# A change to a kernel

A Trainium2 kernel in raw Bass. Each change is traced through the code before it is run; then its result is given, and at the end why.

## The inputs

The reference program's inputs, by name, type and shape:

~~~text
x: float32 [64, 64, 288]
cond_1152: float32 [64, 288]
L0_cond_w_qkv: float32 [288, 864]
L0_cond_b_qkv: float32 [864]
L0_cond_w_proj: float32 [288, 288]
L0_cond_b_proj: float32 [288]
L0_cond_w_fc1: float32 [288, 1152]
L0_cond_b_fc1: float32 [1152]
L0_cond_w_fc2: float32 [1152, 288]
L0_cond_b_fc2: float32 [288]
L0_cond_w_ada: float32 [288, 1728]
L0_cond_b_ada: float32 [1728]
L1_cond_w_adaln: float32 [288, 1728]
L1_cond_b_adaln: float32 [1728]
L1_cond_w_qkv: float32 [288, 864]
L1_cond_b_qkv: float32 [864]
L1_cond_w_proj: float32 [288, 288]
L1_cond_b_proj: float32 [288]
L1_cond_w_gate: float32 [288, 4]
L1_cond_w1: float32 [4, 288, 1152]
L1_cond_b1: float32 [4, 1152]
L1_cond_w2: float32 [4, 1152, 288]
L1_cond_b2: float32 [4, 288]
~~~

## The kernel

This version passes the check below. Parts that the changes do not touch are left out, as marked.

~~~python
import concourse.bass as bass
from concourse import mybir
from contextlib import ExitStack
F32 = mybir.dt.float32
F32R = mybir.dt.float32r
ALU = mybir.AluOpType
ACT = mybir.ActivationFunctionType
AX = mybir.AxisListType
P = 128
NSEQ, SEQ, D = 64, 64, 288
HEADS = 16
HD = D // HEADS
HID = 4 * D
EXPERTS = 4
TILES = NSEQ * SEQ // P
BLK = 2 * P
NB = NSEQ * SEQ // BLK
MCH = HID // P
EPS = 1e-6
LAYERS = 2
PASSES_MLP = 1 + EXPERTS
# ... lines 22 to 28 stand in the diff
DEPTH = ST_GATE
def build(nc, x, cond, w_qkv, b_qkv, w_proj, b_proj, w_up, b_up, w_down, b_down, w_ada, b_ada,
          w_gate, out):
    ctx = ExitStack()
    with ctx:
        def sb(name, shape, dt=F32):
            return ctx.enter_context(nc.sbuf_tensor(name, shape, dt))
        def sem(name):
            return ctx.enter_context(nc.semaphore(name))
        X = sb("X", [P, TILES, D])
        HT = sb("HT", [P, 3, TILES * P])
        hs = [sb(f"hs{i}", [P, 5, BLK], F32R) for i in range(2)]
        ident = sb("ident", [P, P])
# ... lines 42 to 47 stand in the diff
        bqk = [sb(f"bqk{l}", [P, 6]) for l in range(LAYERS)]
        bv = sb("bv", [P, LAYERS, 3])
        bdown_bc = [sb(f"bdown_bc{i}", [P, D]) for i in range(2)]
        bup = [sb(f"bup{i}", [P, MCH]) for i in range(2)]
        logits = sb("logits", [P, TILES, EXPERTS])
        cw = sb("cw", [P, TILES, EXPERTS])
        wg = sb("wg", [P, 3, EXPERTS])
# ... lines 55 to 65 left out
            def take(self, name, shape, dt=F32):
                n = 4
                for k in shape[1:]:
                    n *= k
                t = nc.alloc_sbuf_tensor_at(name, shape, dt, offset=self.at)
                self.at += (n + 31) // 32 * 32
                assert self.at <= top, (name, self.at, top)
                return t
        ctx.enter_context(nc.sbuf_tensor("fence", [P, (top - base) // 4 - 64], F32))
# ... lines 75 to 82 left out
        w1 = [w1a, w1b]
        w1raw = [Region(at_w1b).take("w1a_raw", [P, 5, HID]), Region(base).take("w1b_raw", [P, 5, HID])]
        wrawC = r.take("wrawC", [P, HID])
# ... lines 86 to 93 stand in the diff
        r = Region(base)
        kbd = r.take("kbd", [P, HEADS, BLK])
        qT = [r.take(f"qT{i}", [P, 3, BLK]) for i in range(2)]
        assert r.at <= base + W1_BYTES
        r = Region(base + W1_BYTES)
# ... lines 99 to 105 stand in the diff
        u01 = r.take("u01", [P, 3, P])
# ... lines 107 to 128 stand in the diff
        gemm = [ctx.enter_context(nc.psum_tensor(f"gemm{i}", [P, 512], F32)) for i in range(2)]
# ... lines 130 to 150 stand in the diff
        ot_mm, ot_sb, os_hi, os_lo, pj_mm, y_bias, y_gate, x_attn = map(sem, (
            "ot_mm", "ot_sb", "os_hi", "os_lo", "pj_mm", "y_bias", "y_gate", "x_attn"))
        lg_mm, lg_sb = map(sem, ("lg_mm", "lg_sb"))
# ... lines 154 to 157 left out
        def seven(pe, dst, stationary, moving, w_first):
            for n, (ws, xs, rows) in enumerate(PAIRS):
                a, b = (ws, xs) if w_first else (xs, ws)
                mm = pe.matmul(dst, stationary(a, rows), moving(b, rows),
                               start=(n == 0), stop=(n == len(PAIRS) - 1))
            return mm
# ... lines 164 to 169 left out
        for ph in range(7):
# ... lines 171 to 183 left out
        SLICES = 3
        SPLIT = 2 * SLICES
        SCOLS = HID // SLICES
        def split_w1_hi(act, ph, c):
            w5, cs = w1[ph % 2], slice(c * SCOLS, (c + 1) * SCOLS)
            if c == 0:
                act.wait_ge(w1_in, W1_IN[ph + 1])
            act.activation(w5[:, 0:2, cs], w1raw[ph % 2][:, 2:4, cs], ACT.Copy).then_inc(w_hi, 1)
            act.activation(w5[0:3 * TAIL, 4, cs], wrawC[0:3 * TAIL, cs], ACT.Copy).then_inc(w_hi, 1)
        def split_w1_lo(dve, ph, c):
            w5, cs = w1[ph % 2], slice(c * SCOLS, (c + 1) * SCOLS)
            if c == 0:
                dve.wait_ge(w1_in, W1_IN[ph + 1])
            dve.wait_ge(w_hi, SPLIT * ph + 2 * c + 1)
            dve.tensor_tensor(w5[:, 2:4, cs], w1raw[ph % 2][:, 2:4, cs], w5[:, 0:2, cs].bitcast(F32),
                              ALU.subtract).then_inc(w_lo, 1)
            dve.wait_ge(w_hi, SPLIT * ph + 2 * c + 2)
            low = w5[2 * TAIL:3 * TAIL, 4, cs]
# ... lines 202 to 232 stand in the diff
                pool.memset(head_mask[:, :], 1.0).then_inc(const_done, 1)
                pool.memset(bv[:, :, :], 0.0).then_inc(const_done, 1)
                pool.memset(mhalf[:, :], -0.5).then_inc(const_done, 1)
# ... lines 236 to 239 left out
                for h0, h1 in GROUPS:
# ... lines 241 to 245 left out
                    pool.affine_select(out=part, in_=part, compare_op=ALU.is_ge, fill=0.0,
                                       base=HD - 1, pattern=[[HD, h1 - h0]], channel_multiplier=-1).then_inc(const_done, 1)
                    n += 1
            @block.scalar
# ... lines 250 to 271 stand in the diff
                pe.wait_ge(silu_done, 1)
                for s, (c0, c1) in enumerate(((0, P), (P, 2 * P), (2 * P, D))):
                    mm = pe.transpose(scores[0:c1 - c0, s * NSEQ:(s + 1) * NSEQ], scond[:, c0:c1], ident[0:NSEQ, 0:NSEQ])
# ... lines 275 to 326 stand in the diff
            return ap.rearrange("p (s q k) -> p s q k", s=3, q=2)
        def seq_mod(l, v, b, t):
            return mods[l][:, v, :, bass.ds(4 * b + 2 * t, 2)].unsqueeze(3).to_broadcast([P, 3, 2, SEQ])
# ... lines 330 to 334 left out
        def attention(l):
# ... lines 336 to 341 left out
            def steps(eng, body, after={}):
                for s in range(DEPTH):
                    body(s // 2, s % 2, [0 <= s - k for k in range(nstage)])
                    if s in after:
                        after[s]()
                with eng.Fori(DEPTH // 2, NB // 2) as h:
                    for par in range(2):
                        body(h, par, [True] * nstage)
                for s in range(NB, NB + DEPTH):
                    body(s // 2, s % 2, [s - k < NB for k in range(nstage)])
                    if s in after:
                        after[s]()
            def blk(h, par, k):
                return 2 * h + (par - k), (par - k) % 2
# ... lines 356 to 364 left out
                        return
# ... lines 366 to 372 stand in the diff
                        for par in range(2):
# ... lines 374 to 381 left out
                def _(pool):
# ... lines 383 to 398 left out
                    def body(h, par, live):
# ... lines 400 to 416 left out
                        if live[ST_PROJ]:
                            b, _ = blk(h, par, ST_PROJ)
                            for t in range(2):
                                ts = slice(t * P, (t + 1) * P)
                                pool.wait_ge(os_hi, 4 * L + 4 * b + 2 * t + 2)
                                pool.tensor_tensor(os5[:, 2:4, ts], oT[t][:, 0:2, :],
                                                   os5[:, 0:2, ts].bitcast(F32), ALU.subtract).then_inc(os_lo, 1)
                                pool.wait_ge(os_lo, 4 * L + 4 * b + 2 * t + 1)
# ... lines 425 to 431 stand in the diff
                                pool.wait_ge(y_bias, 2 * L + 2 * b + t + 1)
                                pool.tensor_tensor(y[t][:, :], y[t][:, :], gate_bc[i][:, t, :], ALU.mult).then_inc(y_gate, 1)
                                pool.wait_ge(y_gate, 2 * L + 2 * b + t + 1)
                                pool.tensor_tensor(tile(b, t), tile(b, t), y[t][:, :], ALU.add).then_inc(x_attn, 1)
                        if live[ST_LN2]:
                            shift(1, blk(h, par, ST_LN2)[0])
# ... lines 438 to 443 stand in the diff
                            b, _ = blk(h, par, ST_PV)
# ... lines 445 to 450 left out
                        if live[ST_QK]:
                            b, i = blk(h, par, ST_QK)
                            ge(act, v_mm, 2 * L + 2 * (b - 2) + 2)
                            for t in range(2):
# ... lines 455 to 457 left out
                                act.activation(hs[i][0:3 * TAIL, 4, ts], u[0][t][0:3 * TAIL, 2, :], ACT.Copy).then_inc(h_hi, 1)
                        def exps(t):
                            b, _ = blk(h, par, ST_SCORE)
# ... lines 461 to 473 stand in the diff
                        if live[ST_PROJ]:
                            b, _ = blk(h, par, ST_PROJ)
# ... lines 476 to 481 left out
                        if live[ST_GATE]:
                            b, _ = blk(h, par, ST_GATE)
                            for t in range(2):
                                act.wait_ge(ln_v[1], 2 * L + 2 * b + t + 1)
                                act.activation(HT[:, :, bass.ds(b * BLK + t * P, P)], u[1][t][:, :, :], ACT.Copy).then_inc(ht_done, 1)
# ... lines 487 to 502 stand in the diff
                                vals = gemm[t][:, 0:D].rearrange("p (h o d) -> p h o d", o=2, d=HD)
                                for half in range(2):
                                    for odd in range(2):
                                        act.activation(
# ... lines 507 to 522 stand in the diff
                            rows = P if s < 2 else 3 * TAIL
                            dve.tensor_scalar(bvB[0:rows, s, :], onesr[0:rows, :], bv[0:rows, l, s:s + 1], None, ALU.mult).then_inc(bv_done, 1)
# ... lines 525 to 573 left out
                    def body(h, par, live):
# ... lines 575 to 589 left out
                        if live[ST_PV]:
                            b, _ = blk(h, par, ST_PV)
                            for t in range(2):
# ... lines 593 to 600 left out
                                dve.tensor_copy(o[t][:, D:XCOLS].rearrange("p (r c) -> p r c", r=REP - 1),
# ... lines 602 to 614 stand in the diff
                                dve.wait_ge(lg_mm, 2 * b + t + 1)
                                dve.tensor_copy(logits[:, bass.ds(2 * b + t, 1), :].rearrange("p o e -> p (o e)"),
# ... lines 617 to 625 left out
                        if live[ST_LN2]:
                            ln_scale(1, blk(h, par, ST_LN2)[0])
# ... lines 628 to 642 stand in the diff
                            mm = pe.matmul(tbank[0][:, 0:D], bvB[0:rows, s, :], w5[0:rows, ws, 3 * D:HID].bitcast(F32),
# ... lines 644 to 647 left out
                    def transposes(src, dst):
                        for s in range(3):
                            mm = pe.transpose(dst[:, s * P:(s + 1) * P], src[:, s * P:(s + 1) * P], ident[:, :])
                        return mm
                    def score(h, par, t):
# ... lines 653 to 660 stand in the diff
                                mm = pe.matmul(scores[half * SEQ:(half + 1) * SEQ, h0 * SEQ:h1 * SEQ],
                                               qT[i][0:M, g, js], kbd[0:M, h0:h1, js], start=True, stop=True)
# ... lines 663 to 673 left out
                    def body(h, par, live):
# ... lines 675 to 688 left out
                        if live[ST_PV]:
                            b, i = blk(h, par, ST_PV)
                            pe.wait_ge(v_sb, 8 * L + 8 * b + 8)
                            for t in range(2):
# ... lines 693 to 699 left out
                                mm.then_inc(pv_mm, 1)
# ... lines 701 to 714 stand in the diff
                                pe.wait_ge(ln_v[1], 2 * L + 2 * b + t + 1)
# ... lines 716 to 719 left out
                                mm.then_inc(lg_mm, 1)
# ... lines 721 to 727 stand in the diff
                        if live[ST_PROJ]:
                            b, _ = blk(h, par, ST_PROJ)
# ... lines 730 to 742 left out
                        if live[ST_LN2]:
                            b, _ = blk(h, par, ST_LN2)
                            for t in range(2):
# ... lines 746 to 752 stand in the diff
                for g in passes:
                    body(g, 0, 0)
                    body(g, 1, 1)
                    body(g, 2, 0)
                    with eng.Fori(2, NB // 2) as h:
                        body(g, 2 * h - 1, 1)
                        body(g, 2 * h, 0)
                    body(g, NB - 1, 1)
# ... lines 761 to 770 left out
            with nc.Block() as block:
# ... lines 772 to 807 left out
                def _(pool):
                    for g in passes:
                        N = NB * g
# ... lines 811 to 817 left out
                def _(act):
                    def split(g, b, i):
                        N = NB * g
                        ge(act, f1_mm, MCH * N + MCH * (b - 1))
                        cols = bass.ds(b * BLK, BLK)
# ... lines 823 to 832 stand in the diff
                            act.wait_ge(f1_mm, n + 1)
                            ge(act, g_lo, n - 2)
# ... lines 835 to 847 left out
                def _(dve):
                    def split(g, b, i):
                        N = NB * g
# ... lines 851 to 872 left out
                    def body(g, b, i):
                        first = isinstance(b, int) and b == 0
                        for m in range(MCH):
# ... lines 876 to 887 left out
                            if splits_next(g, b, m):
# ... lines 889 to 895 stand in the diff
                                split(*behind(g, b), 1 - i)
                    steps(dve, body)
                    evacuate(passes[-1], NB - 1, 1)
                @block.tensor
                def _(pe):
# ... lines 901 to 908 left out
                    def down(g, b, i, m):
                        N = NB * g
# ... lines 911 to 935 left out
        def routing(dve, m):
            def link(op):
# ... lines 938 to 964 stand in the diff
        mlp(list(range(1, PASSES_MLP)))
# ... lines 966 to 981 left out
    w1 = given("w1", L1_cond_w1)
# ... lines 983 to 1005 left out
~~~

## The check

Each version is built for the chip and then run in the instruction-level simulator with its race detector on. The run must end, and the outputs must be finite and agree with the reference within bounds. A version can fail by a data race, a semaphore race, a deadlock, NaN or inf, wrong values, a read of memory that it has not written, or a refusal by the build. The simulator fills memory that was never written with NaN and refuses most reads of bytes that still belong to an earlier tile. The race detector takes semaphore waits and drains, with what follows from them, as order. Queue order serves between TensorE's matmuls and transposes, except in the row-tile case below; on another engine it does not order a compute instruction's write after an earlier compute instruction's read, whatever the distance. It also counts as data races, when nothing orders them, two engines on one PSUM bank and 32-partition quadrant, reads included; two matmuls from different row tiles of one tiling mode into one bank and quadrant; and two Pool instructions in which different Q7 cores both read or both write the same 16 partitions, the cores being counted from each operand's start partition. A wait on an engine's compute instruction covers its earlier compute instructions. Most reads of SBUF or PSUM bytes last written under another tensor's name are refused, padding included.

## Change 1, to the kernel above

~~~diff
--- before.py
+++ after.py
@@ -22,7 +22,15 @@
 TAIL = D - 2 * P
 REP = P // TAIL
 XCOLS = 3 * P
-GROUPS = [(0, 6), (6, 11), (11, 16)]
+GROUPS = [(0, 7), (7, 14), (14, 16)]
+KEYS2 = 64
+M2 = KEYS2 + (GROUPS[2][1] - GROUPS[2][0]) * HD
+K_, Q_ = 1, 0
+QK_ITEMS = [[(K_, 0, 0)], [(K_, 1, 0)], [(Q_, 0, 0)], [(Q_, 1, 0)], [(K_, 2, KEYS2), (Q_, 2, 0)]]
+QK_SB = [0, 1, 2, 3, 4, 6]
+KBD_DVE = [(0, 7), (7, 8)]
+KBD_POOL = (8, 11)
+KBD_ACT = list(range(11, HEADS))
 PAIRS = [(0, 0, P), (1, 1, P), (0, 2, P), (1, 3, P), (2, 0, P), (3, 1, P), (4, 4, 3 * TAIL)]
 VW = HD + 1
 ST_LN1, ST_QK, ST_SCORE, ST_PV, ST_PROJ, ST_LN2, ST_GATE = range(7)
@@ -42,6 +50,7 @@
         mods = [sb(f"mods{l}", [P, 4, 3, NSEQ]) for l in range(LAYERS)]
         head_mask = sb("head_mask", [P, HEADS])
         mhalf = sb("mhalf", [P, 2])
+        warm = sb("warm", [P, 2])
         gate_bc = [sb(f"gate_bc{i}", [P, 2, D]) for i in range(2)]
         y = [sb(f"y{t}", [P, D]) for t in range(2)]
         bproj_bc = [sb(f"bproj_bc{l}", [P, D]) for l in range(LAYERS)]
@@ -86,8 +95,9 @@
         gel = [r.take(f"gel{i}", [P, BLK]) for i in range(3)]
         gelu_hi = [r.take(f"gelu_hi{i}", [P, BLK], F32R) for i in range(3)]
         gelu_lo = [r.take(f"gelu_lo{i}", [P, BLK], F32R) for i in range(3)]
-        rank = r.take("rank", [P, EXPERTS, TILES])
-        cmp = r.take("cmp", [P, TILES])
+        rank = r.take("rank", [P, TILES, EXPERTS])
+        cmp = r.take("cmp", [P, TILES, EXPERTS])
+        ncmp = r.take("ncmp", [P, TILES])
         lmax = r.take("lmax", [P, TILES])
         esel = r.take("esel", [P, TILES, EXPERTS])
         esum = r.take("esum", [P, TILES])
@@ -99,7 +109,7 @@
         kT = r.take("kT", [P, 3, BLK])
         vbd = [r.take(f"vbd{i}", [P, 4, HEADS // 2, 2 * VW]) for i in range(2)]
         os5 = r.take("os5", [P, 5, BLK], F32R)
-        u00 = r.take("u00", [P, 3, P])
+        wqk2 = r.take("wqk2", [P, 5, M2], F32R)
         assert r.at <= base + W1_BYTES + 2 * WDN_BYTES
         r = Region(base + W1_BYTES + 2 * WDN_BYTES)
         prob = [r.take(f"prob{t}", [P, HEADS, SEQ]) for t in range(2)]
@@ -107,22 +117,23 @@
         assert r.at <= at_w1b
         r = Region(at_rest)
         probT = [r.take(f"probT{t}", [P, 8 * P]) for t in range(2)]
-        u = [[u00, u01], [r.take(f"u1{t}", [P, 3, P]) for t in range(2)]]
+        u = [[r.take("u00", [P, 3, P]), u01], [r.take(f"u1{t}", [P, 3, P]) for t in range(2)]]
         o = [r.take(f"o{t}", [P, XCOLS]) for t in range(2)]
         oT = [r.take(f"oT{t}", [P, 3, P]) for t in range(2)]
         r = Region(r.at - 2 * 4 * 3 * P)
         bvB = r.take("bvB", [P, 3, P])
         onesr = r.take("onesr", [P, P])
         r = Region(base)
-        wada = [r.take(f"wada{l}", [P, 3, 6 * D]) for l in range(LAYERS)]
+        wada0 = r.take("wada0", [P, 3, 6 * D])
         cnd = r.take("cnd", [NSEQ, D])
         scond = r.take("scond", [NSEQ, D])
         scT = r.take("scT", [P, 3, NSEQ])
         assert r.at <= at_w1b
-        ada = [HT[0:NSEQ, 0, 6 * D * l:6 * D * (l + 1)] for l in range(LAYERS)]
-        adaC = [HT[0:NSEQ, 1, 4 * P * l:4 * P * (l + 1)].rearrange("b (v r c) -> b v r c", v=4, r=REP)
+        free = HT[:, :, :].rearrange("p s n -> p (s n)")
+        wada = [wada0, free[:, 0:3 * 6 * D].rearrange("p (s n) -> p s n", s=3)]
+        ada = [free[0:NSEQ, (18 + 6 * l) * D:(24 + 6 * l) * D] for l in range(LAYERS)]
+        adaC = [free[0:NSEQ, 30 * D + 4 * P * l:30 * D + 4 * P * (l + 1)].rearrange("b (v r c) -> b v r c", v=4, r=REP)
                 for l in range(LAYERS)]
-        bada = [HT[0:NSEQ, 2, 6 * D * l:6 * D * (l + 1)] for l in range(LAYERS)]
         gates_d = nc.dram_tensor("gates_d", (LAYERS, 2, NSEQ, D), F32).ap()
         scores = ctx.enter_context(nc.psum_tensor("scores", [P, 1024], F32))
         probT_ps = ctx.enter_context(nc.psum_tensor("probT_ps", [P, 1024], F32))
@@ -130,21 +141,23 @@
         tbank = [ctx.enter_context(nc.psum_tensor(f"tbank{i}", [P, 512], F32)) for i in range(2)]
         up_ps = [scores[:, 0:BLK], scores[:, 512:512 + BLK], probT_ps[:, 0:BLK]]
         down_ps = [[gemm[0], gemm[1]], [tbank[0], tbank[1]]]
-        x_first, x_rest, cond_in, small_in, gates_out = map(sem, (
-            "x_first", "x_rest", "cond_in", "small_in", "gates_out"))
+        x_first, x_rest, cond_in = map(sem, ("x_first", "x_rest", "cond_in"))
+        small_in = [sem(f"small_in{l}") for l in range(LAYERS)]
+        bias_in = [sem(f"bias_in{i}") for i in range(2)]
+        gates_out = [sem(f"gates_out{l}") for l in range(LAYERS)]
         wada_in = [sem(f"wada_in{l}") for l in range(LAYERS)]
-        w1_in, wdn_in, bias_in, out_done = map(sem, ("w1_in", "wdn_in", "bias_in", "out_done"))
+        w1_in, wdn_in, out_done = map(sem, ("w1_in", "wdn_in", "out_done"))
         gate_in = [sem(f"gate_in{i}") for i in range(2)]
         const_done, silu_done, silu_mm, silu_sb = map(sem, ("const_done", "silu_done", "silu_mm", "silu_sb"))
         ada_mm, ada_sb, adaC_sb, mods_mm, mods_sb = map(sem, ("ada_mm", "ada_sb", "adaC_sb", "mods_mm", "mods_sb"))
-        w_hi, w_lo, wd_hi, wd_lo, bv_done, bv_mm, bp_done, vbd_init = map(sem, (
-            "w_hi", "w_lo", "wd_hi", "wd_lo", "bv_done", "bv_mm", "bp_done", "vbd_init"))
+        w_hi, w_lo, wd_hi, wd_lo, w2_done, bv_done, bv_mm, bp_done, vbd_init = map(sem, (
+            "w_hi", "w_lo", "wd_hi", "wd_lo", "w2_done", "bv_done", "bv_mm", "bp_done", "vbd_init"))
         ln_stats, ln_mv, ln_ve, ln_rstd, ln_xn, ln_T, ln_u, ln_v = (
             [sem(f"{n}{k}") for k in range(2)] for n in (
                 "ln_stats", "ln_mv", "ln_ve", "ln_rstd", "ln_xn", "ln_T", "ln_u", "ln_v"))
         h_hi, h_lo, ht_done = map(sem, ("h_hi", "h_lo", "ht_done"))
-        qk_mm, qk_sb, v_mm, v_sb, kbd_done, kbd_act = map(sem, (
-            "qk_mm", "qk_sb", "v_mm", "v_sb", "kbd_done", "kbd_act"))
+        qk_mm, qk_sb, v_mm, v_sb, kbd_done, kbd_act, kbd_pool = map(sem, (
+            "qk_mm", "qk_sb", "v_mm", "v_sb", "kbd_done", "kbd_act", "kbd_pool"))
         s_mm, s_max, s_sub, s_exp = map(sem, ("s_mm", "s_max", "s_sub", "s_exp"))
         pt_mm, pt_sb, pv_mm, o_rec, o_norm, o_full = map(sem, (
             "pt_mm", "pt_sb", "pv_mm", "o_rec", "o_norm", "o_full"))
@@ -202,31 +215,75 @@
             dve.tensor_tensor(low, wrawC[2 * TAIL:3 * TAIL, cs], low.bitcast(F32), ALU.subtract).then_inc(w_lo, 1)
         def load_mlp_bias(sp, g):
             sp.dma_start(bup[g % 2][:, :], b_up[g].rearrange("(m p) -> p m", p=P),
-                         allow_slow_non_contiguous=True).then_inc(bias_in, 16)
-            sp.dma_start(bdown_bc[g % 2][:, :], b_down[g].unsqueeze(0).to_broadcast([P, D])).then_inc(bias_in, 16)
+                         allow_slow_non_contiguous=True).then_inc(bias_in[g % 2], 16)
+            sp.dma_start(bdown_bc[g % 2][:, :], b_down[g].unsqueeze(0).to_broadcast([P, D])).then_inc(bias_in[g % 2], 16)
         NADA = 6 * D // 4
-        ada_ps = [gemm[0], gemm[1], tbank[0], tbank[1]]
-        SMALL = 2 + LAYERS * (6 + 4 + 1)
+        ada_ps = [[gemm[0], gemm[1], tbank[0], tbank[1]],
+                  [probT_ps[:, 0:512], probT_ps[:, 512:1024], scores[:, 512:1024], scores[:, 0:512]]]
+        mods_ps = [gemm, tbank]
+        SMALL = 6 + 4 + 1
+        def load_ada(sp, l):
+            sp.dma_start(wada[l][:, 0:2, :], w_ada[l][0:2 * P, :].rearrange("(s p) n -> p s n", p=P)).then_inc(wada_in[l], 16)
+            sp.dma_start(wada[l][0:TAIL, 2, :], w_ada[l][2 * P:D, :]).then_inc(wada_in[l], 16)
+            sp.dma_start(ada[l], b_ada[l].unsqueeze(0).to_broadcast([NSEQ, 6 * D])).then_inc(wada_in[l], 16)
+        def load_x(sp, q, done):
+            sp.dma_start(X[:, 8 * q:8 * q + 8, :],
+                         x[1024 * q:1024 * q + 1024, :].rearrange("(t p) c -> p t c", p=P)).then_inc(done, 16)
+        def store_gates(sp, l):
+            sp.wait_ge(ada_sb, 4 * l + 4)
+            for q in range(2):
+                c0 = (2 + 3 * q) * D
+                sp.dma_start(gates_d[l, q], ada[l][:, c0:c0 + D]).then_inc(gates_out[l], 16)
+        def ada_product(pe, l, j):
+            if j == 0:
+                pe.wait_ge(wada_in[l], 48)
+            for k, rows in enumerate((P, P, TAIL)):
+                mm = pe.matmul(ada_ps[l][j][0:NSEQ, 0:NADA], scT[0:rows, k, :], wada[l][0:rows, k, j * NADA:(j + 1) * NADA],
+                               start=(k == 0), stop=(k == 2))
+            mm.then_inc(ada_mm, 1)
+        def ada_bias(dve, l, j):
+            cs = slice(j * NADA, (j + 1) * NADA)
+            if j == 0:
+                dve.wait_ge(wada_in[l], 48)
+            dve.wait_ge(ada_mm, 4 * l + j + 1)
+            dve.tensor_tensor(ada[l][:, cs], ada_ps[l][j][0:NSEQ, 0:NADA], ada[l][:, cs], ALU.add).then_inc(ada_sb, 1)
+        def repeat_tails(dve, l):
+            dve.wait_ge(ada_sb, 4 * l + 4)
+            for v, part in enumerate((0, 1, 3, 4)):
+                c0 = part * D + 2 * P
+                dve.tensor_copy(adaC[l][:, v, :, :], ada[l][:, c0:c0 + TAIL].unsqueeze(1).to_broadcast([NSEQ, REP, TAIL])).then_inc(adaC_sb, 1)
+        def mods_transposes(pe, l):
+            pe.wait_ge(ada_sb, 4 * l + 4)
+            pe.wait_ge(adaC_sb, 4 * l + 4)
+            for v, part in enumerate((0, 1, 3, 4)):
+                for s in range(3):
+                    c0 = (3 * (v % 2) + s) * NSEQ
+                    src = (ada[l][:, part * D + s * P:part * D + (s + 1) * P] if s < 2 else
+                           adaC[l][:, v, :, :].rearrange("b r c -> b (r c)"))
+                    mm = pe.transpose(mods_ps[l][v // 2][:, c0:c0 + NSEQ], src, ident[0:NSEQ, 0:NSEQ])
+                mm.then_inc(mods_mm, 1)
+        def mods_copy(dve, l):
+            for v in range(4):
+                dve.wait_ge(mods_mm, 4 * l + v // 2 * 2 + 2)
+                c0 = 3 * (v % 2) * NSEQ
+                src = mods_ps[l][v // 2][:, c0:c0 + 3 * NSEQ].rearrange("p (s b) -> p s b", s=3)
+                if v % 2:
+                    dve.tensor_scalar(mods[l][:, v, :, :], src, 1.0, None, ALU.add).then_inc(mods_sb, 1)
+                else:
+                    dve.tensor_copy(mods[l][:, v, :, :], src).then_inc(mods_sb, 1)
         with nc.Block() as block:
             @block.sync
             def _(sp):
                 sp.dma_start(cnd[:, :], cond).then_inc(cond_in, 16)
-                for l in range(LAYERS):
-                    sp.dma_start(wada[l][:, 0:2, :], w_ada[l][0:2 * P, :].rearrange("(s p) n -> p s n", p=P)).then_inc(wada_in[l], 16)
-                    sp.dma_start(wada[l][0:TAIL, 2, :], w_ada[l][2 * P:D, :]).then_inc(wada_in[l], 16)
-                    sp.dma_start(bada[l], b_ada[l].unsqueeze(0).to_broadcast([NSEQ, 6 * D])).then_inc(wada_in[l], 16)
+                load_ada(sp, 0)
+                load_ada(sp, 1)
                 load_w1(sp, 0)
                 load_w1C(sp, 0)
-                for q in range(4):
-                    sp.dma_start(X[:, 8 * q:8 * q + 8, :],
-                                 x[1024 * q:1024 * q + 1024, :].rearrange("(t p) c -> p t c", p=P)).then_inc(x_rest if q else x_first, 16)
+                load_x(sp, 0, x_first)
+                for q in range(1, 4):
+                    load_x(sp, q, x_rest)
                 for l in range(LAYERS):
-                    sp.wait_ge(ada_sb, 4 * l + 4)
-                    for q in range(2):
-                        c0 = (2 + 3 * q) * D
-                        sp.dma_start(gates_d[l, q], ada[l][:, c0:c0 + D]).then_inc(gates_out, 16)
-                sp.wait_ge(small_in, 16 * SMALL)
-                sp.wait_ge(bias_in, 64)
+                    store_gates(sp, l)
             @block.gpsimd
             def _(pool):
                 pool.memset(ident[:, :], 0.0).then_inc(const_done, 1)
@@ -250,22 +307,23 @@
             def _(act):
                 act.wait_ge(cond_in, 16)
                 act.activation(scond[:, :], cnd[:, :], ACT.Silu).then_inc(silu_done, 1)
+                for c in range(SLICES):
+                    split_w1_hi(act, 0, c)
                 act.wait_ge(const_done, 4)
-                act.dma_start(wg[:, 0:2, :], w_gate[0:2 * P, :].rearrange("(s p) n -> p s n", p=P)).then_inc(small_in, 16)
-                act.dma_start(wg[0:TAIL, 2, :], w_gate[2 * P:D, :]).then_inc(small_in, 16)
                 for l in range(LAYERS):
                     for g, (h0, h1) in enumerate(GROUPS):
                         for q in range(2):
-                            act.dma_start(bqk[l][0:(h1 - h0) * HD, 3 * (1 - q) + g:3 * (1 - q) + g + 1],
-                                           b_qkv[l][q * D + h0 * HD:q * D + h1 * HD].unsqueeze(1)).then_inc(small_in, 16)
+                            p0 = KEYS2 if q == K_ and g == 2 else 0
+                            act.dma_start(bqk[l][p0:p0 + (h1 - h0) * HD, 3 * q + g:3 * q + g + 1],
+                                           b_qkv[l][q * D + h0 * HD:q * D + h1 * HD].unsqueeze(1)).then_inc(small_in[l], 16)
                     for s, p0, rows in ((0, 0, P), (1, 0, P), (2, 0, TAIL), (2, 2 * TAIL, TAIL)):
                         c0 = 2 * D + s * P
-                        act.dma_start(bv[p0:p0 + rows, l, s:s + 1], b_qkv[l][c0:c0 + rows].unsqueeze(1)).then_inc(small_in, 16)
-                    act.dma_start(bproj_bc[l][:, :], b_proj[l].unsqueeze(0).to_broadcast([P, D])).then_inc(small_in, 16)
+                        act.dma_start(bv[p0:p0 + rows, l, s:s + 1], b_qkv[l][c0:c0 + rows].unsqueeze(1)).then_inc(small_in[l], 16)
+                    act.dma_start(bproj_bc[l][:, :], b_proj[l].unsqueeze(0).to_broadcast([P, D])).then_inc(small_in[l], 16)
+                act.dma_start(wg[:, 0:2, :], w_gate[0:2 * P, :].rearrange("(s p) n -> p s n", p=P)).then_inc(small_in[1], 16)
+                act.dma_start(wg[0:TAIL, 2, :], w_gate[2 * P:D, :]).then_inc(small_in[1], 16)
                 load_mlp_bias(act, 0)
                 load_mlp_bias(act, 1)
-                for c in range(SLICES):
-                    split_w1_hi(act, 0, c)
             @block.tensor
             def _(pe):
                 pe.wait_ge(const_done, 11)
@@ -275,52 +333,33 @@
                 mm.then_inc(silu_mm, 1)
                 pe.wait_ge(silu_sb, 1)
                 for l in range(LAYERS):
-                    pe.wait_ge(wada_in[l], 48)
                     for j in range(4):
-                        if l:
-                            pe.wait_ge(ada_sb, j + 1)
-                        for k, rows in enumerate((P, P, TAIL)):
-                            mm = pe.matmul(ada_ps[j][0:NSEQ, 0:NADA], scT[0:rows, k, :], wada[l][0:rows, k, j * NADA:(j + 1) * NADA],
-                                           start=(k == 0), stop=(k == 2))
-                        mm.then_inc(ada_mm, 1)
-                    pe.wait_ge(adaC_sb, 4 * l + 4)
-                    for v, part in enumerate((0, 1, 3, 4)):
-                        if l and v % 2 == 0:
-                            pe.wait_ge(mods_sb, 2 + v)
-                        for s in range(3):
-                            c0 = (v // 2) * 512 + (3 * (v % 2) + s) * NSEQ
-                            src = (ada[l][:, part * D + s * P:part * D + (s + 1) * P] if s < 2 else
-                                   adaC[l][:, v, :, :].rearrange("b r c -> b (r c)"))
-                            mm = pe.transpose(scores[:, c0:c0 + NSEQ], src, ident[0:NSEQ, 0:NSEQ])
-                        mm.then_inc(mods_mm, 1)
+                        ada_product(pe, l, j)
+                for l in range(LAYERS):
+                    mods_transposes(pe, l)
             @block.vector
             def _(dve):
                 dve.wait_ge(silu_mm, 1)
                 dve.tensor_copy(scT[:, 0:2, :], scores[:, 0:2 * NSEQ].rearrange("p (s b) -> p s b", s=2))
                 dve.tensor_copy(scT[0:TAIL, 2, :], scores[0:TAIL, 2 * NSEQ:3 * NSEQ]).then_inc(silu_sb, 1)
                 for l in range(LAYERS):
-                    dve.wait_ge(wada_in[l], 48)
                     for j in range(4):
-                        cs = slice(j * NADA, (j + 1) * NADA)
-                        dve.wait_ge(ada_mm, 4 * l + j + 1)
-                        dve.tensor_tensor(ada[l][:, cs], ada_ps[j][0:NSEQ, 0:NADA], bada[l][:, cs], ALU.add).then_inc(ada_sb, 1)
-                    dve.wait_ge(ada_sb, 4 * l + 4)
-                    for v, part in enumerate((0, 1, 3, 4)):
-                        c0 = part * D + 2 * P
-                        dve.tensor_copy(adaC[l][:, v, :, :], ada[l][:, c0:c0 + TAIL].unsqueeze(1).to_broadcast([NSEQ, REP, TAIL])).then_inc(adaC_sb, 1)
-                    for v in range(4):
-                        dve.wait_ge(mods_mm, 4 * l + v // 2 * 2 + 2)
-                        c0 = (v // 2) * 512 + 3 * (v % 2) * NSEQ
-                        src = scores[:, c0:c0 + 3 * NSEQ].rearrange("p (s b) -> p s b", s=3)
-                        if v % 2:
-                            dve.tensor_scalar(mods[l][:, v, :, :], src, 1.0, None, ALU.add).then_inc(mods_sb, 1)
-                        else:
-                            dve.tensor_copy(mods[l][:, v, :, :], src).then_inc(mods_sb, 1)
+                        ada_bias(dve, l, j)
+                    repeat_tails(dve, l)
+                for l in range(LAYERS):
+                    mods_copy(dve, l)
                 for c in range(SLICES):
                     split_w1_lo(dve, 0, c)
         def ge(eng, s, value):
             if not isinstance(value, int) or value > 0:
                 eng.wait_ge(s, value)
+        def group_of(head):
+            return next(g for g, (h0, h1) in enumerate(GROUPS) if h0 <= head < h1)
+        def mask_heads(eng, h0, h1):
+            g = group_of(h0)
+            M, nh = (GROUPS[g][1] - GROUPS[g][0]) * HD, h1 - h0
+            return eng.tensor_tensor(kbd[0:M, h0:h1, :], kT[0:M, g, :].unsqueeze(1).to_broadcast([M, nh, BLK]),
+                                     head_mask[0:M, h0:h1].unsqueeze(2).to_broadcast([M, nh, BLK]), ALU.mult)
         def tile(b, t):
             return X[:, bass.ds(2 * b + t, 1), :].rearrange("p o c -> p (o c)")
         def slots(ap):
@@ -366,7 +405,7 @@
             with nc.Block() as block:
                 @block.sync
                 def _(sp):
-                    sp.wait_ge(gates_out, 32 * LAYERS)
+                    sp.wait_ge(gates_out[l], 32)
                     gate_load(sp, l, 0, 0, 0)
                     gate_load(sp, l, 0, 1, 1)
                     with sp.Fori(1, NB // 2) as h:
@@ -425,7 +464,13 @@
                                 pool.tensor_tensor(os5[TAIL:2 * TAIL, 4, ts], oT[t][TAIL:2 * TAIL, 2, :],
                                                    os5[TAIL:2 * TAIL, 4, ts].bitcast(F32), ALU.subtract).then_inc(os_lo, 1)
                                 pool.wait_ge(os_lo, 4 * L + 4 * b + 2 * t + 2)
-                            g, i = blk(h, par, ST_PROJ)
+                        if live[ST_QK]:
+                            b, _ = blk(h, par, ST_QK)
+                            pool.wait_ge(qk_sb, 6 * L + 6 * b + QK_SB[2])
+                            ge(pool, s_mm, 2 * L + 2 * (b - 1) + 2)
+                            mask_heads(pool, *KBD_POOL).then_inc(kbd_pool, 1)
+                        if live[ST_PROJ]:
+                            b, i = blk(h, par, ST_PROJ)
                             for t in range(2):
                                 if t == 0:
                                     pool.wait_ge(gate_in[i], 256 * ph + 32 * (h + (par - ST_PROJ) // 2) + 32)
@@ -438,6 +483,12 @@
                     steps(pool, body)
                 @block.scalar
                 def _(act):
+                    act.activation(warm[:, 0:1], mhalf[:, 0:1], ACT.Exp)
+                    c0 = GROUPS[2][0] * HD
+                    for slots_, rows in ((slice(0, 4), P), (slice(4, 5), 3 * TAIL)):
+                        act.activation(wqk2[0:rows, slots_, 0:KEYS2], w1[0][0:rows, slots_, c0:c0 + KEYS2].bitcast(F32), ACT.Copy).then_inc(w2_done, 1)
+                        act.activation(wqk2[0:rows, slots_, KEYS2:M2], w1[0][0:rows, slots_, D + c0:2 * D].bitcast(F32), ACT.Copy).then_inc(w2_done, 1)
+                    act.wait_ge(small_in[l], 16 * SMALL + 32 * l)
                     act.wait_ge(vbd_init, 6 * (l + 1))
                     def body(h, par, live):
                         if live[ST_PV]:
@@ -461,13 +512,15 @@
                             act.wait_ge(s_sub, 2 * L + 2 * b + t + 1)
                             act.activation(prob[t][:, :, :], prob[t][:, :, :], ACT.Exp, scale=float(HD) ** -0.5).then_inc(s_exp, 1)
                         def mask_keys(b, first, end):
-                            h0, h1 = GROUPS[2]
-                            M = (h1 - h0) * HD
                             if first == 0:
                                 ge(act, s_mm, 2 * L + 2 * (b - 1) + 2)
-                                act.wait_ge(qk_sb, 6 * L + 6 * b + 3)
-                            for n in range(h0 + first, h0 + end):
-                                act.activation(kbd[0:M, n, :], kT[0:M, 2, :], ACT.Copy,
+                                act.wait_ge(qk_sb, 6 * L + 6 * b + QK_SB[2])
+                            if first == 3:
+                                act.wait_ge(qk_sb, 6 * L + 6 * b + QK_SB[5])
+                            for n in KBD_ACT[first:end]:
+                                g = group_of(n)
+                                M = (GROUPS[g][1] - GROUPS[g][0]) * HD
+                                act.activation(kbd[0:M, n, :], kT[0:M, g, :], ACT.Copy,
                                                scale=head_mask[0:M, n:n + 1]).then_inc(kbd_act, 1)
                         if live[ST_SCORE]:
                             exps(0)
@@ -487,16 +540,18 @@
                         if live[ST_QK]:
                             b, i = blk(h, par, ST_QK)
                             ge(act, s_mm, 2 * L + 2 * (b - 2) + 2)
-                            for n in range(6):
-                                g = n % 3
-                                M = (GROUPS[g][1] - GROUPS[g][0]) * HD
+                            ge(act, kbd_pool, L + b)
+                            for n, item in enumerate(QK_ITEMS):
+                                act.wait_ge(qk_mm, 5 * L + 5 * b + n + 1)
                                 if n < 2:
-                                    ge(act, kbd_done, 2 * L + 2 * (b - 1) + g + 1)
-                                act.wait_ge(qk_mm, 6 * L + 6 * b + n + 1)
-                                dst = qT[i][0:M, g, :] if n >= 3 else kT[0:M, g, :]
-                                act.activation(dst, gemm[n % 2][0:M, 0:BLK], ACT.Identity, bias=bqk[l][0:M, n:n + 1]).then_inc(qk_sb, 1)
-                                if n >= 3:
-                                    mask_keys(b, n - 3, n - 2)
+                                    ge(act, kbd_done, 2 * L + 2 * (b - 1) + n + 1)
+                                for q, g, p0 in item:
+                                    M = (GROUPS[g][1] - GROUPS[g][0]) * HD
+                                    dst = (qT[i] if q == Q_ else kT)[0:M, g, :]
+                                    act.activation(dst, gemm[(n + 1) % 2][p0:p0 + M, 0:BLK], ACT.Identity,
+                                                   bias=bqk[l][p0:p0 + M, 3 * q + g:3 * q + g + 1]).then_inc(qk_sb, 1)
+                                if n in (2, 3):
+                                    mask_keys(b, n - 2, n - 1)
                             ge(act, pv_mm, 2 * L + 2 * (b - 2) + 2)
                             for t in range(2):
                                 act.wait_ge(v_mm, 2 * L + 2 * b + t + 1)
@@ -507,16 +562,22 @@
                                             vbd[i][odd * SEQ:(odd + 1) * SEQ, 2 * t + half, :, odd * VW:odd * VW + HD],
                                             vals[half * SEQ:(half + 1) * SEQ, :, odd, :], ACT.Copy).then_inc(v_sb, 1)
                         if live[ST_QK]:
-                            mask_keys(b, 3, 5)
+                            mask_keys(b, 2, 3)
+                            mask_keys(b, 3, len(KBD_ACT))
                         if live[ST_SCORE]:
                             exps(1)
                     def next_weights():
                         for c in range(SLICES):
                             split_w1_hi(act, ph + 1, c)
-                    steps(act, body, {NB + ST_PROJ - 1: next_weights})
+                    def ada_out_of_HT():
+                        if l == 0:
+                            act.wait_ge(gates_out[0], 32)
+                            act.wait_ge(gates_out[1], 32)
+                    steps(act, body, {DEPTH - 1: ada_out_of_HT, NB + ST_PROJ - 1: next_weights})
                 @block.vector
                 def _(dve):
                     def value_bias():
+                        dve.wait_ge(small_in[l], 16 * SMALL + 32 * l)
                         dve.memset(onesr[:, :], 1.0).then_inc(bv_done, 1)
                         dve.wait_ge(bv_done, 4 * l + 1)
                         for s in range(3):
@@ -602,13 +663,10 @@
                                                 o[t][:, 2 * P:D].unsqueeze(1).to_broadcast([P, REP - 1, TAIL])).then_inc(o_full, 1)
                         if live[ST_QK]:
                             b, _ = blk(h, par, ST_QK)
-                            for g, (h0, h1) in enumerate(GROUPS[:2]):
-                                M, nh = (h1 - h0) * HD, h1 - h0
-                                dve.wait_ge(qk_sb, 6 * L + 6 * b + g + 1)
+                            for g, (h0, h1) in enumerate(KBD_DVE):
+                                dve.wait_ge(qk_sb, 6 * L + 6 * b + QK_SB[g + 1])
                                 ge(dve, s_mm, 2 * L + 2 * (b - 1) + 2)
-                                dve.tensor_tensor(kbd[0:M, h0:h1, :], kT[0:M, g, :].unsqueeze(1).to_broadcast([M, nh, BLK]),
-                                                  head_mask[0:M, h0:h1].unsqueeze(2).to_broadcast([M, nh, BLK]),
-                                                  ALU.mult).then_inc(kbd_done, 1)
+                                mask_heads(dve, h0, h1).then_inc(kbd_done, 1)
                         if l and live[ST_GATE]:
                             b, _ = blk(h, par, ST_GATE)
                             for t in range(2):
@@ -628,15 +686,19 @@
                     def rest_of_x():
                         if l == 0:
                             dve.wait_ge(x_rest, 48)
-                    def next_weights():
-                        for c in range(SLICES):
-                            split_w1_lo(dve, ph + 1, c)
+                    def next_weights(c):
+                        return lambda: split_w1_lo(dve, ph + 1, c)
                     if l == 0:
                         dve.wait_ge(x_first, 16)
-                    steps(dve, body, {0: value_bias, 1: proj_bias, 3: rest_of_x, NB + ST_PROJ - 1: next_weights})
+                    value_bias()
+                    after = {1: proj_bias, 3: rest_of_x}
+                    for c in range(SLICES):
+                        after[NB + ST_PROJ - 1 + c] = next_weights(c)
+                    steps(dve, body, after)
                 @block.tensor
                 def _(pe):
                     w5 = w1[0]
+                    pe.wait_ge(w2_done, 4 * (l + 1))
                     def proj_bias():
                         pe.wait_ge(bv_done, 4 * l + 4)
                         for n, (s, ws, rows) in enumerate(((0, 0, P), (0, 2, P), (1, 1, P), (1, 3, P), (2, 4, 3 * TAIL))):
@@ -653,8 +715,9 @@
                         b, i = blk(h, par, ST_SCORE)
                         ge(pe, s_sub, 2 * L + 2 * b + t)
                         pe.wait_ge(kbd_done, 2 * L + 2 * b + 2)
-                        pe.wait_ge(kbd_act, 5 * L + 5 * b + 5)
-                        for g, h0, h1 in ((0, 0, 6), (1, 6, 8), (1, 8, 11), (2, 11, 16)):
+                        pe.wait_ge(kbd_act, len(KBD_ACT) * (L + b + 1))
+                        pe.wait_ge(kbd_pool, L + b + 1)
+                        for g, h0, h1 in ((0, 0, 7), (1, 7, 8), (1, 8, 14), (2, 14, 16)):
                             M = (GROUPS[g][1] - GROUPS[g][0]) * HD
                             for half in range(2):
                                 js = slice((2 * t + half) * SEQ, (2 * t + half + 1) * SEQ)
@@ -701,14 +764,19 @@
                         if live[ST_QK]:
                             b, i = blk(h, par, ST_QK)
                             pe.wait_ge(h_lo, 4 * L + 4 * b + 4)
-                            for n in range(6):
-                                h0, h1 = GROUPS[n % 3]
-                                M = (h1 - h0) * HD
-                                c0 = (1 - n // 3) * D + h0 * HD
+                            for n, item in enumerate(QK_ITEMS):
                                 if n >= 2:
-                                    pe.wait_ge(qk_sb, 6 * L + 6 * b + n - 1)
-                                seven(pe, gemm[n % 2][0:M, 0:BLK], lambda s, r: w5[0:r, s, c0:c0 + M],
-                                      lambda s, r: hs[i][0:r, s, :], True).then_inc(qk_mm, 1)
+                                    pe.wait_ge(qk_sb, 6 * L + 6 * b + QK_SB[n - 1])
+                                q, g, _ = item[0]
+                                h0, h1 = GROUPS[g]
+                                M, c0 = (h1 - h0) * HD, q * D + h0 * HD
+                                if len(item) == 1:
+                                    mm = seven(pe, gemm[(n + 1) % 2][0:M, 0:BLK], lambda s, r: w5[0:r, s, c0:c0 + M],
+                                               lambda s, r: hs[i][0:r, s, :], True)
+                                else:
+                                    mm = seven(pe, gemm[(n + 1) % 2][0:M2, 0:BLK], lambda s, r: wqk2[0:r, s, :],
+                                               lambda s, r: hs[i][0:r, s, :], True)
+                                mm.then_inc(qk_mm, 1)
                         if l and live[ST_GATE]:
                             b, _ = blk(h, par, ST_GATE)
                             for t in range(2):
@@ -721,7 +789,7 @@
                         if live[ST_QK]:
                             b, i = blk(h, par, ST_QK)
                             for t in range(2):
-                                pe.wait_ge(qk_sb, 6 * L + 6 * b + 4 + t + 1)
+                                pe.wait_ge(qk_sb, 6 * L + 6 * b + QK_SB[4 + t])
                                 ts = slice(t * P, (t + 1) * P)
                                 seven(pe, gemm[t][:, 0:D], lambda s, r: hs[i][0:r, s, ts],
                                       lambda s, r: w5[0:r, s, 2 * D:3 * D], False).then_inc(v_mm, 1)
@@ -746,7 +814,7 @@
                                 pe.wait_ge(ln_xn[1], 4 * L + 4 * b + 2 * t + 2)
                                 tbank_free(pe, h, par, live, LN2, t)
                                 transposes(u[1][t][:, :, :].rearrange("p s k -> p (s k)"), tbank[t]).then_inc(ln_T[1], 1)
-                    steps(pe, body, {1: proj_bias, 2: proj_bias_read})
+                    steps(pe, body, {0: proj_bias, 2: proj_bias_read})
         def mlp(passes):
             l = min(passes[0], 1)
             def steps(eng, body):
@@ -823,10 +891,11 @@
                         act.activation(hs[i][:, 0:2, :], HT[:, 0:2, cols], ACT.Copy).then_inc(m_hi, 1)
                         act.activation(hs[i][0:3 * TAIL, 4, :], HT[0:3 * TAIL, 2, cols], ACT.Copy).then_inc(m_hi, 1)
                     split(passes[0], 0, 0)
+                    act.activation(warm[:, 1:2], mhalf[:, 1:2], ACT.Gelu_apprx_tanh)
                     def body(g, b, i):
                         first = isinstance(b, int) and b == 0
                         if first:
-                            act.wait_ge(bias_in, 32 * (g + 1))
+                            act.wait_ge(bias_in[g % 2], 32 * (g // 2 + 1))
                             act.wait_ge(wdn_in, 16 * (g + 1))
                         for m in range(MCH):
                             n = MCH * NB * g + MCH * b + m
@@ -889,7 +958,7 @@
                                 split_w1_lo(dve, phase_of_mlp(g) + 1, m // SLICES)
                             if m == 2:
                                 if isinstance(b, int) and b == 1:
-                                    dve.wait_ge(bias_in, 32 * (g + 1))
+                                    dve.wait_ge(bias_in[g % 2], 32 * (g // 2 + 1))
                                 if before(g, b):
                                     evacuate(*before(g, b), 1 - i)
                             if m == 5 and behind(g, b):
@@ -938,27 +1007,28 @@
                 op.then_inc(route_step, 1)
                 route_steps[0] += 1
                 dve.wait_ge(route_step, route_steps[0])
-            lg = [logits[:, :, e] for e in range(EXPERTS)]
             if m == 0:
                 link(dve.tensor_reduce(out=lmax[:, :], in_=logits[:, :, :], axis=AX.X, op=ALU.max))
                 dve.tensor_tensor(esel[:, :, :], logits[:, :, :], lmax[:, :].unsqueeze(2).to_broadcast([P, TILES, EXPERTS]),
                                   ALU.subtract).then_inc(route, 1)
                 link(dve.memset(rank[:, :, :], 0.0))
-            elif m <= EXPERTS:
-                e = m - 1
-                for j in range(EXPERTS):
-                    if j != e:
-                        link(dve.tensor_tensor(cmp[:, :], lg[j], lg[e], ALU.is_ge if j < e else ALU.is_gt))
-                        link(dve.tensor_tensor(rank[:, e, :], rank[:, e, :], cmp[:, :], ALU.add))
-            elif m in (6, 7):
+            elif m < EXPERTS:
+                j = m - 1
+                n = EXPERTS - 1 - j
+                wins = cmp[:, :, 0:n]
+                link(dve.tensor_tensor(wins, logits[:, :, j:j + 1].to_broadcast([P, TILES, n]), logits[:, :, j + 1:EXPERTS], ALU.is_ge))
+                link(dve.tensor_tensor(rank[:, :, j + 1:EXPERTS], rank[:, :, j + 1:EXPERTS], wins, ALU.add))
+                link(dve.tensor_reduce(out=ncmp[:, :], in_=wins, axis=AX.X, op=ALU.add))
+                link(dve.tensor_tensor(rank[:, :, j], rank[:, :, j], ncmp[:, :], ALU.subtract))
+            elif m in (5, 6):
                 dve.wait_ge(route_e, 1)
-                for e in (2 * (m - 6), 2 * (m - 6) + 1):
-                    link(dve.tensor_scalar(cmp[:, :], rank[:, e, :], 2.0, None, ALU.is_lt))
-                    link(dve.tensor_tensor(esel[:, :, e], esel[:, :, e], cmp[:, :], ALU.mult))
+                for e in (2 * (m - 5), 2 * (m - 5) + 1):
+                    link(dve.tensor_scalar(ncmp[:, :], rank[:, :, e], 2.0 - (EXPERTS - 1 - e), None, ALU.is_lt))
+                    link(dve.tensor_tensor(esel[:, :, e], esel[:, :, e], ncmp[:, :], ALU.mult))
             elif m == 8:
                 link(dve.tensor_reduce(out=esum[:, :], in_=esel[:, :, :], axis=AX.X, op=ALU.add))
-                link(dve.reciprocal(cmp[:, :], esum[:, :]))
-                link(dve.tensor_tensor(cw[:, :, :], esel[:, :, :], cmp[:, :].unsqueeze(2).to_broadcast([P, TILES, EXPERTS]), ALU.mult))
+                link(dve.reciprocal(lmax[:, :], esum[:, :]))
+                link(dve.tensor_tensor(cw[:, :, :], esel[:, :, :], lmax[:, :].unsqueeze(2).to_broadcast([P, TILES, EXPERTS]), ALU.mult))
         attention(0)
         mlp([0])
         attention(1)
~~~

### Trace

1. The diff in order.
- Constants: `GROUPS` becomes 7/7/2 heads; `QK_ITEMS` has five products, `QK_SB` their cumulative copies; kbd heads go to DVE 0-7, Pool 8-10, Act 11-15.
- Buffers: `warm`, `wqk2`, `ncmp` are new; `u00` moves; `rank`/`cmp` change shape.
- Setup: `wada[1]` goes into `HT`, where `ada` and `adaC` are repacked; semaphores `small_in`, `bias_in`, `gates_out` are split; ada/mods use more PSUM.
- Pool gains a mask; Act copies `wqk2` and waits `small_in[l]`; QK is rewritten.
- `value_bias` and PE `proj_bias` move earlier; DVE weight splits spread out.
- MLP `bias_in` waits and routing change.

2. HT packing. `free` has 3*4096 = 12288 elements. `wada[1]` takes 0..5184, the two `ada` 5184..8640, `adaC` 8640..9664: disjoint and inside. Bias is loaded straight into `ada` and added in place after `wada_in[l]` 48. HT's attention writer is Act at ST_GATE, s >= 6; hook `DEPTH - 1` = 5 waits both `gates_out` at 32 first, so the store DMAs have read. Closed.

3. Setup PSUM. The last product of l=1 writes `scores[:, 0:512]`, where the silu transposes were; PE waited `silu_sb`, which sits on DVE's second copy and covers the first. `mods_ps[0]` is gemm and `mods_ps[1]` is tbank; both were last read by `ada_bias` of layer 0, covered by `ada_sb` 4. `mods_copy` waits 4l+2 for v=0,1 and 4l+4 for v=2,3, so a bank's two groups are finished before DVE reads it. No collision.

4. Split semaphores. `small_in[0]` gets 11 DMAs = 176, `small_in[1]` 11+2 = 208; the waits 16*11+32*l are the full totals, so no partial count can satisfy them. `bias_in[g%2]`: g=0 waits 32, g=2 64, g=4 96. `wg` on PE has no direct wait, but DVE waits `small_in[1]` before its steps, and the LN2 chain PE waits for follows it.

5. `wqk2`, [P,5,100]. c0 = 14*18 = 252; columns 0:64 copy 252..316 (36 query columns and 28 fillers), 64:100 copy 540..576 (keys). Slots 0-3 have 128 rows and slot 4 has 96, exactly what `seven` reads. PE waits `w2_done` 4(l+1), all four copies. Output partitions 0:36 are queries and 64:100 keys; Act reads at start 64 with `bqk[64:100]`, which the DMA fills at `p0` 64. Every byte read is written.

6. Gemm alternation. Items 0..4 use gemm 1,0,1,0,1. Item 2 waits QK_SB[1]=1 (item 0 copied), item 3 waits 2, item 4 waits 3. V t=0 on gemm[0] waits 4 (item 3), t=1 on gemm[1] waits 6 (both copies of item 4). At the next block PE waits `h_lo`, which follows Act's `h_hi`, queued after the previous V evacuation on Act; against that evacuation the swap of first bank is covered for both.

7. Could Act overwrite kT group 1 while the previous block's masks still read it? DVE head 7: `kbd_done` 2(b-1)+2. Pool heads 8-10: `kbd_pool` L+b. Act's own heads 11-13 need order, since queue order does not serve. In the same body, before QK, `exps(0)` for block b-1 waits `s_sub`, which follows that block's score, which waits `kbd_act` 5(L+b). For b=1 that is all five of block 0. Group 2 gets the same cover, plus the `s_mm` wait in `mask_keys(b,0,1)` ahead of item 4. Ordered.

8. Mask values and counts. Heads 11, 12 after items 2, 3; head 13 after V; 14, 15 after the QK_SB[5]=6 wait. All of `KBD_ACT[0:5]` increments once, five per block. Score pieces 0-7, 7-8, 8-14, 14-16 break at head 8 = column 512, the bank edge. K rows 126 or 36, always from partition 0, so no differing row tiles within a mode.

9. Is there a cycle with Pool? Pool waits `qk_sb` 2 and `s_mm` of b-1, both produced without Pool's later work; score b-1 needs the Pool mask from the body before. Act blocks on `s_mm` after copy 3; PE item 4 needs only 3, and V t=0 needs 4, where before item 5 needed 4 and V needed 5 with Act blocking after copy 4. The same slack. `b, i` is recomputed for Pool's second PROJ part. Pool operands all start at partition 0, so cores stay on their own partitions.

10. `proj_bias` on PE now follows step 0 and writes `tbank[0]`; DVE reads it after step 1 and `proj_bias_read` stays after step 2. Would LN1 transposes at s=0, 1 hit that bank? LN1's destination lines are left out. The read wait standing after step 2 fits a tbank first used at s=3 by PV, and bodies 1 and 2 then cannot touch it. `bvB`/`onesr` overlay `oT`, first used later, and `value_bias` now runs still earlier. If LN1 used tbank, `bv_done` would not cover DVE's step 0 reads; the printed lines do not show that.

11. Late splits: hooks 19, 20, 21, and the epilogue's last s is 16+6-1 = 21, so all run; `w_hi` comes from Act at 19. `warm` reads initialised `mhalf`.

12. Routing. Stored rank_j = earlier wins minus own wins; true rank adds 3-j, so `< 2-(3-e)` is equivalent, ties included. Each dependent operation is linked. `lmax` is reused after later links cover its reader. `route_e` is awaited at m=5 instead of 6; the Act line giving it is left out.

13. Space: `at_rest` grows by 1536 bytes and `wqk2` exceeds `u00` by 464; totals cannot be formed and the asserts guard them.

14. No certain fault stands. The riskiest access is Act's rewrite of kT group 1, closed by `exps(0)` waiting `s_sub` with `kbd_pool` and `kbd_done`; the residual doubt is `tbank[0]` after step 0. The forecast is a pass.

Verdict before the run: it passes the check (chance of passing: 71 in 100).

### Result

The version passed the check.

## Why change 1 passed

A near version failed with a semaphore race:

~~~text
SemaphoreRace: Activation (I-4324) waits for semaphore $111 bias_in >= 32, which can be met by Activation (I-181) (incremented it to 16), Activation (I-182) (incremented it to 32) and also by Activation (I-183) (incremented it to 48), Activation (I-184) (incremented it to 64): on hardware the wait may pass after either.
~~~

From that version to this one:

~~~diff
--- before.py
+++ after.py
@@ -144,7 +144,8 @@
         x_first, x_rest, cond_in = map(sem, ("x_first", "x_rest", "cond_in"))
         small_in = [sem(f"small_in{l}") for l in range(LAYERS)]
+        bias_in = [sem(f"bias_in{i}") for i in range(2)]
         gates_out = [sem(f"gates_out{l}") for l in range(LAYERS)]
         wada_in = [sem(f"wada_in{l}") for l in range(LAYERS)]
-        w1_in, wdn_in, bias_in, out_done = map(sem, ("w1_in", "wdn_in", "bias_in", "out_done"))
+        w1_in, wdn_in, out_done = map(sem, ("w1_in", "wdn_in", "out_done"))
         gate_in = [sem(f"gate_in{i}") for i in range(2)]
         const_done, silu_done, silu_mm, silu_sb = map(sem, ("const_done", "silu_done", "silu_mm", "silu_sb"))
@@ -215,6 +216,6 @@
         def load_mlp_bias(sp, g):
             sp.dma_start(bup[g % 2][:, :], b_up[g].rearrange("(m p) -> p m", p=P),
-                         allow_slow_non_contiguous=True).then_inc(bias_in, 16)
-            sp.dma_start(bdown_bc[g % 2][:, :], b_down[g].unsqueeze(0).to_broadcast([P, D])).then_inc(bias_in, 16)
+                         allow_slow_non_contiguous=True).then_inc(bias_in[g % 2], 16)
+            sp.dma_start(bdown_bc[g % 2][:, :], b_down[g].unsqueeze(0).to_broadcast([P, D])).then_inc(bias_in[g % 2], 16)
         NADA = 6 * D // 4
         ada_ps = [[gemm[0], gemm[1], tbank[0], tbank[1]],
@@ -895,5 +896,5 @@
                         first = isinstance(b, int) and b == 0
                         if first:
-                            act.wait_ge(bias_in, 32 * (g + 1))
+                            act.wait_ge(bias_in[g % 2], 32 * (g // 2 + 1))
                             act.wait_ge(wdn_in, 16 * (g + 1))
                         for m in range(MCH):
@@ -958,5 +959,5 @@
                             if m == 2:
                                 if isinstance(b, int) and b == 1:
-                                    dve.wait_ge(bias_in, 32 * (g + 1))
+                                    dve.wait_ge(bias_in[g % 2], 32 * (g // 2 + 1))
                                 if before(g, b):
                                     evacuate(*before(g, b), 1 - i)
~~~

The weakest place is the MLP bias load. `load_mlp_bias(act, 0)` and `load_mlp_bias(act, 1)` are issued one after the other, and the change deletes `sp.wait_ge(bias_in, 64)`, which in the kernel before it held the first block until all four DMAs had landed.

The near version kept one `bias_in` with that wait gone. Its message says the Activation wait for 32 can be met by I-181 and I-182, which bring the count to 32, and also by I-183 and I-184, which bring it to 64. By issue order these are likely the loads for g=0 and g=1. The wait for g=0 could then pass on increments of g=1 while `bup[0]` or `bdown_bc[0]` is still landing.

The deciding rule stands in the message and in the Trainium skill's page "DMA: Bandwidth & Descriptors": DMAs in flight on one semaphore can fill each other's count, so a wait for less than all of them cannot tell which slot has landed unless each slot in flight has its own.

`bias_in = [sem(f"bias_in{i}") for i in range(2)]`, with `32 * (g // 2 + 1)` on both waiters, does that: 32 on `bias_in[0]` is the whole of the two loads of g=0. For g of 2 and more the waits are 64 and 96; the lines that issue those loads are left out, and the passing run covers them.

On a chip. No chip run of this version is shown, and a pass in the simulator leaves that open.

The trace in hindsight. The forecast was right. Step 4 touched the deciding place but only listed g=0 32, g=2 64, g=4 96 for `bias_in`. Its full-total argument was made for `small_in` (176 and 208, recounted correctly), and neither it nor step 1 named the removed `sp.wait_ge(bias_in, 64)`, whose loss the split makes up for.

One sentence of step 9 is false as written: Pool operands do not all start at partition 0, since the printed `os5[TAIL:2 * TAIL, 4, ts]` and its `oT` input start at 32. The operands of the new mask do start at 0, and `pool.wait_ge(os_lo, 4 * L + 4 * b + 2 * t + 2)` stands between that instruction and the mask, so the conclusion holds.

`HT` 9664 of 12288, `wqk2` 2000 bytes against 1536, and the last hook at 21 recount correctly. The 464 of step 13 is the raw difference; `take` rounds `wqk2` up to 2016 bytes, so its region grows by 480.

Step 10 rested on left-out LN1 lines and a guess about the first use of `tbank`; step 12 on the unseen `route_e` increment; step 13 on totals that could not be formed. The pass settles all three for the check.

To carry over. When a change removes an early wait that drained several DMAs counted on one semaphore, check whether each later partial-count wait can now be met by another load still in flight. Separate semaphores per buffer close this when each wait equals everything then issued on its semaphore.
